# A change to a kernel

A Trainium2 kernel in raw Bass. Each change is traced through the code before it is run; then its result is given, and at the end why.

## The inputs

From the reference program:

~~~python
kernel_name = 'mk_adaln_attn_ffn_d2_seqx_r4_0ed9b6'
~~~

The reference program's inputs, by name, type and shape:

~~~text
x: float32 [4, 512, 512]
fside_BxSxS_0: float32 [4, 512, 512]
cond_512: float32 [4, 128]
L0_cond_w: float32 [512]
L0_cond_u: float32 [512]
L0_attn_Wq: float32 [512, 2048]
L0_attn_Wk: float32 [512, 2048]
L0_attn_Wv: float32 [512, 2048]
L0_attn_Wg: float32 [512, 48]
L0_attn_Wo: float32 [2048, 512]
L0_cond2_w: float32 [512]
L0_cond2_u: float32 [512]
L0_ffn_router_w: float32 [8, 512]
L0_ffn_gate_w: float32 [8, 352, 512]
L0_ffn_up_w: float32 [8, 352, 512]
L0_ffn_down_w: float32 [8, 512, 352]
L1_cond_w: float32 [512]
L1_cond_u: float32 [512]
L1_attn_w_attn: float32 [512, 1536]
L1_attn_b_attn: float32 [1536]
L1_attn_w_proj: float32 [512, 512]
L1_attn_b_proj: float32 [512]
L1_cond2_w: float32 [512]
L1_cond2_u: float32 [512]
L1_ffn_W0: float32 [2048, 512]
L1_ffn_bias0: float32 [2048]
L1_ffn_W1: float32 [512, 2048]
L1_ffn_bias1: float32 [512]
~~~

## The kernel

This version passes the check below. Parts that the changes do not touch are left out, as marked.

~~~python
from contextlib import ExitStack
import numpy as np
import concourse.bass as bass
from concourse import mybir
ALU = mybir.AluOpType
ACT = mybir.ActivationFunctionType
AX = mybir.AxisListType.X
F32 = mybir.dt.float32
F16 = mybir.dt.float16
BF16 = mybir.dt.bfloat16
I32 = mybir.dt.int32
P = 128
B, T, C = 4, 512, 512
CC = C // P
TT = T // P
# ... lines 16 to 22 left out
H0, D0 = 16, 128
NBLK, BLK = 8, 64
WIN = 64
H1, D1 = 16, 32
HPC = P // D1
E, I = 8, 352
# ... lines 29 to 33 left out
WSCALE = 64.0
# ... lines 35 to 47 left out
TILE_SLOT = (0, 1, 3, 2)
# ... lines 49 to 78 left out
class Wkv:
    def __init__(self, k, ctx, name, tiles, slots, raws=1, apart=None, scans=None, decays=None, front=None):
# ... lines 81 to 84 left out
        def sb(n, s):
            return ctx.enter_context(nc.sbuf_tensor(f"{name}_{n}", s, F32))
# ... lines 87 to 121 left out
    def act_log(self, act, u, slot, b, n, stores):
# ... lines 123 to 125 left out
        act.activation(self.nl[slot][:, 1, :], self.backward_sum(u, 0), ACT.Ln,
                       scale=self.constant("omd", b, n)).then_inc(self.s["ln"], 1)
# ... lines 128 to 132 left out
    def pool_ekv(self, pool, tile, u):
        pool.wait_ge(self.s["ek"], u + 1)
        pool.tensor_tensor(self.ekv[:], self.ek[:], self.kt[tile][:], ALU.mult).then_inc(self.s["ekv"], 1)
    def pool_eukv(self, pool, tile, u):
        pool.wait_ge(self.s["euk"], u + 1)
        pool.tensor_tensor(self.eukv[:], self.euk[:], self.kt[tile][:], ALU.mult).then_inc(self.s["eukv"], 1)
# ... lines 139 to 164 left out
    def dve_euk(self, dve, u, b, n):
# ... lines 166 to 168 left out
        dve.tensor_scalar(self.euk[:], self.raw(u)[:], self.constant("eu", b, n), self.constant("cap", b, n),
                          ALU.mult, ALU.min).then_inc(s["euk"], 1)
# ... lines 171 to 181 left out
    def dve_forward_ek(self, dve, u, b, n):
# ... lines 183 to 186 left out
        dve.tensor_tensor_scan(self.forward_sums(u)[:, 0, :], self.decay(b, n), self.ek[:], 0.0,
                               ALU.mult, ALU.add).then_inc(s["scan"], 1)
    def dve_forward_ekv(self, dve, u, b, n):
        s = self.s
        dve.wait_ge(s["ekv"], u + 1)
        dve.tensor_tensor_scan(self.forward_sums(u)[:, 1, :], self.decay(b, n), self.ekv[:], 0.0,
                               ALU.mult, ALU.add).then_inc(s["scan"], 1)
        dve.wait_ge(s["scan"], u * 2 + 2)
        dve.tensor_scalar(self.tail[:], self.forward_sums(u)[:, :, T - 1], self.constant("beyond", b, n), None,
                          ALU.mult).then_inc(s["tail"], 1)
    def dve_backward(self, dve, u, b, n, m):
        s = self.s
        if m == 0:
            dve.wait_ge(s["tail"], u + 1)
            if not (isinstance(u, int) and u == 0):
                dve.wait_ge(s["ln" if self.apart is None else "den"], u)
                dve.wait_ge(s["num"], u)
        dve.tensor_tensor_scan(self.backward_sum(u, m)[:, ::-1], self.decay(b, n, not self.in_front(u)),
                               self.forward_sums(u)[:, m, ::-1], self.tail[:, m:m + 1],
                               ALU.mult, ALU.add).then_inc(s["back"], 1)
# ... lines 207 to 217 left out
def wkv_setup(k):
# ... lines 219 to 222 left out
    with ExitStack() as tmp:
        def sb(n, s):
            return tmp.enter_context(nc.sbuf_tensor("ws_" + n, s, F32))
# ... lines 226 to 231 left out
        with nc.Block() as block:
# ... lines 233 to 238 left out
            def _(act):
# ... lines 240 to 243 left out
                act.activation(dk[:], ew[:], ACT.Exp, scale=-1.0).then_inc(act_step, 1)
# ... lines 245 to 271 left out
class RouterInput:
    def __init__(self, k, ctx):
        def sb(n, s):
            return ctx.enter_context(k.nc.sbuf_tensor(n, s, F32, side="right"))
        k.yr = sb("router_y", [P, B, CC, T])
        k.logits = sb("router_logits", [P, NT, E])
        k.top = sb("router_top", [P, NT, 8])
def layer0_attn(k):
    nc, d = k.nc, k.d
    G = H0 // CC
    HEADS = B * H0
    GROUPS = B * CC
    with ExitStack() as ctx:
        def sb(n, s, dt=F32):
            return ctx.enter_context(nc.sbuf_tensor("a0_" + n, s, dt))
        zeros = sb("zeros", [P, C])
        wraw = k.yr[:, 1].rearrange("p c n -> p (c n)")[:, 0:3 * CC * D0].rearrange(
            "p (m c n) -> p m c n", m=3, c=CC)
        wr = sb("wr", [P, CC, E])
        w16 = sb("w16", [P, 2, 2, 3, CC, D0], F16)
        wo16 = sb("wo16", [P, 2, CC, G, C], F16)
# ... lines 293 to 324 left out
        wo_raw = (acc, k.yr[:, 0])
        banks = ctx.enter_context(nc.psum_tensor("ps0_s", [P, 3, 512], F32))
        ps = [banks[:, i, :] for i in range(3)]
        psq = [ctx.enter_context(nc.psum_tensor(f"ps0_q{i}", [P, 512], F32)) for i in range(2)]
# ... lines 329 to 349 left out
        def cols(t, j, lo=0, hi=None):
            bank, c0 = score_columns0(j)
            hi = P * (j + 1) if hi is None else hi
            return t[bank][:, c0 + lo:c0 + hi] if isinstance(t, list) else t[:, bank, c0 + lo:c0 + hi]
        def win(t, j):
            return cols(t, j, max(0, P * j - WIN))
        def wcols(t, j):
            lo = 0 if j else WIN
            return t[:, j, lo:] if len(t.shape) == 3 else t[:, lo:]
        def window_exp(j):
            return {0: pso[:, 0:P], 3: pso[:, P:P + 3 * BLK], 2: pso[:, P + 3 * BLK:], 1: ewn1[:]}[j]
        def wo_piece(m):
            return wo_raw[min(m // G, 1)][:, m % G, :]
# ... lines 363 to 370 left out
        kept = nc.dram_tensor("wqkv0_split", [H0] + list(w16.shape[:1]) + list(w16.shape[2:]), F16)
# ... lines 372 to 374 left out
        def slot_of(p):
            return p // H0, p // G, p % G
        def has_next(p):
            return p < HEADS - H0
        def output_of(p):
            return p - (G + 2) if p >= G + 2 else None
        def late_piece(p):
            return {2: 8, 3: 9, 4: 10, 5: 11, 8: 12, 9: 13, 10: 14, 11: 15}.get(p)
        LATE = (B - 1) * CC
        OUTPUTS = GROUPS * CC
        def late_of(p):
            m = p - (HEADS - H0)
            return m if 0 <= m < LATE else None
        def late_terms(m):
            if m < LATE:
                return (yf[:], wkv.kt[0][:]) if m % 2 else (wkv.nl[0][:, 0, :], wkv.nl[0][:, 1, :])
            t = (wkv.nl[0], ra, rb, wkv.nl[1])[m - LATE]
            return t[:, 0, :], t[:, 1, :]
        def late_loaded(m):
            return (terms_loaded[m % 2], 32 * (m // 2 + 1)) if m < LATE else (terms_loaded[2 + m - LATE], 32)
        def out_bank(n):
            return {OUTPUTS - 4: psq[1][:], OUTPUTS - 3: ps[0], OUTPUTS - 2: ps[1]}.get(n, psv[:])
        with nc.Block() as block:
            @block.sync
            def _(sp):
                def weights(h):
                    src = d["wqkv0"][h].rearrange("p k c n -> p k c n")
                    sp.dma_start(wraw[:], src).then_inc(s["wraw"], 16)
                def keep(h):
                    sp.dma_start(kept[h], w16[:, h % 2]).then_inc(s[f"w_kept{h % 2}"], 16)
                def fetch(g):
                    sp.wait_ge(s["vproj"], g - 1)
                    sp.dma_start(w16[:, g % 2], kept[g % H0]).then_inc(s[f"w_ready{g % 2}"], 16)
# ... lines 408 to 439 left out
                def wo_load(c):
                    sp.dma_start(wo_raw[min(c, 1)][:], d["wo"][:, c * G:(c + 1) * G]).then_inc(s[f"wo_raw{min(c, 1)}"], 16)
# ... lines 442 to 448 left out
                sp.dma_start(wr[:], d["router"]).then_inc(s["router"], 16)
# ... lines 450 to 454 left out
                sp.wait_ge(s["wo_lo"], G)
                for co in range(CC):
                    residual(0, co)
                sp.wait_ge(s["wo_lo"], 2 * G)
                wo_load(2)
                for p in range(HEADS):
# ... lines 461 to 463 left out
                    if p + 1 < H0:
                        sp.wait_ge(s[f"w_ready{(p + 1) % 2}"], ready(p + 1))
# ... lines 466 to 468 left out
                    elif p + 1 < HEADS:
                        if p + 1 == H0:
                            for parity in range(2):
                                sp.wait_ge(s[f"w_kept{parity}"], 16 * (H0 // 2))
                        fetch(p + 1)
                    if p == 6:
                        sp.wait_ge(s["wo_lo"], 3 * G)
# ... lines 476 to 481 left out
                    if late_of(p) is not None:
                        if p == HEADS - H0:
                            sp.wait_ge(s["yf"], B * CC)
                            sp.wait_ge(s["ylo"], B * CC)
                            sp.wait_ge(wkv.stored[1], 16 * LATE)
                        late_load(late_of(p))
                sp.wait_ge(s["y"], LATE)
# ... lines 489 to 498 left out
            def _(pool):
# ... lines 500 to 516 left out
                def y_low(b, c):
                    n = b * CC + c
                    pool.wait_ge(s["yhi"], n + 1)
                    pool.tensor_tensor(y16[b % 2][:, 1, c, :], yf[:], y16[b % 2][:, 0, c, :],
                                       ALU.subtract).then_inc(s["ylo"], 1)
                def o_low(g):
                    group, i = divmod(g, G)
                    pool.wait_ge(s["o_hi"], g + 1)
                    pool.tensor_tensor(o16[:, group % 2, 1, i, :], of[:], o16[:, group % 2, 0, i, :],
                                       ALU.subtract).then_inc(s["o_lo"], 1)
                def split(h):
                    pool.wait_ge(s["whi"], h + 1)
                    pool.tensor_tensor(w16[:, h % 2, 1], wraw[:], w16[:, h % 2, 0],
                                       ALU.subtract).then_inc(s[f"w_ready{h % 2}"], 16)
                def wo_low(m):
                    pool.wait_ge(s["wo_hi"], m + 1)
                    pool.tensor_tensor(wo16[:, 1, m // G, m % G, :], wo_piece(m), wo16[:, 0, m // G, m % G, :],
                                       ALU.subtract).then_inc(s["wo_lo"], 1)
                def rope(g, n):
                    out = kk[:, NBLK:] if n else q[:]
                    pool.wait_ge(s["swapped"], g * 2 + n + 1)
                    pool.tensor_tensor(rb[:, n, :], rb[:, n, :], rot[:, 2 * n + 1, :],
                                       ALU.mult).then_inc(s["roped"], 1)
# ... lines 540 to 543 left out
                def qk_low(g):
                    pool.wait_ge(s["q_hi"], g + 1)
                    pool.tensor_tensor(q16[:, g % 2, 1], q[:], q16[:, g % 2, 0], ALU.subtract).then_inc(s["qk_lo"], 1)
                    pool.wait_ge(s["k_hi"], g + 1)
                    pool.tensor_tensor(k16[:, g % 2, 1], kk[:], k16[:, g % 2, 0], ALU.subtract).then_inc(s["qk_lo"], 1)
# ... lines 549 to 551 left out
                pool.tensor_tensor(wg16[:, 1], wg[:], wg16[:, 0], ALU.subtract).then_inc(s["wg_lo"], 1)
                split(0)
                for c in range(1, CC):
                    wkv.pool_prepare(pool, c % 2, c)
                    wo_low(2 * c - 2)
                    y_low(0, c - 1)
                    wo_low(2 * c - 1)
                    if c == 1:
                        split(1)
                y_low(0, CC - 1)
                for m in range(2 * CC - 2, 2 * G):
                    wo_low(m)
                wkv.pool_prepare(pool, 0, next_unit(0))
                for p in range(LAST):
# ... lines 566 to 572 left out
                    if i == 1 and p < HEADS:
                        wkv.pool_prepare(pool, 1, this_unit(it))
                    if i == 3 and p + 1 < HEADS - H0:
                        wkv.pool_prepare(pool, 0, next_unit(it + 1))
                    if 1 <= p <= HEADS:
# ... lines 578 to 587 stand in the diff
                o_low(HEADS - 1)
            @block.scalar
            def _(act):
                def split(h):
# ... lines 592 to 601 stand in the diff
                    act.wait_ge(s["wo64"], m + 1)
                    act.activation(wo16[:, 0, m // G, m % G, :], wo_piece(m), ACT.Copy).then_inc(s["wo_hi"], 1)
                def y_log(n):
                    out = front_sg if n < CC else sg[:]
                    act.wait_ge(s["x_loaded"], n * 16 + 16)
                    if n:
                        act.wait_ge(s["yf"], n)
                    act.activation(out, xc[:], ACT.Exp, scale=-1.0).then_inc(s["sig_step"], 1)
                    act.wait_ge(s["sig_step"], n + 1)
                    act.activation(out, out, ACT.Ln, bias=1.0).then_inc(s["sig"], 1)
                def late_log(m):
                    n = B * CC + m
                    b, c = divmod(m, CC)
                    if m < LATE:
                        act.wait_ge(s["x_loaded"], n * 16 + 16)
                    else:
                        act.wait_ge(s["acc"], OUTPUTS - CC + c + 1)
                    y = k.yr[:, b, c, :]
                    act.activation(y, xc[:] if m < LATE else acc[:, c, :], ACT.Exp,
                                   scale=-1.0).then_inc(s["sig_step"], 1)
                    act.wait_ge(s["sig_step"], n + 1)
                    act.activation(y, y, ACT.Ln, bias=1.0).then_inc(s["sig"], 1)
                def late_invert(m):
                    y = k.yr[:, m // CC, m % CC, :]
                    act.wait_ge(s["lsum"], B * CC + m + 1)
                    act.activation(y, y, ACT.Exp, scale=-1.0).then_inc(s["inv"], 1)
                def y_invert(n):
                    out = front_sg if n < CC else sg[:]
                    act.wait_ge(s["lsum"], n + 1)
                    act.activation(out, out, ACT.Exp, scale=-1.0).then_inc(s["inv"], 1)
                def y_high(b, c):
                    act.wait_ge(s["yf"], b * CC + c + 1)
                    act.activation(y16[b % 2][:, 0, c, :], yf[:], ACT.Copy).then_inc(s["yhi"], 1)
# ... lines 635 to 639 left out
                act.activation(wg[:], wg[:], ACT.Copy, scale=WSCALE).then_inc(s["wg64"], 1)
                act.wait_ge(s["wg64"], 1)
                act.activation(wg16[:, 0], wg[:], ACT.Copy).then_inc(s["wg_hi"], 1)
# ... lines 643 to 654 left out
                def swap(g, n):
                    act.wait_ge(s["cosed"], g * 2 + n + 1)
                    act.activation(rb[0:64, n, :], psq[n][64:P, :], ACT.Copy)
                    act.activation(rb[64:P, n, :], psq[n][0:64, :], ACT.Copy).then_inc(s["swapped"], 1)
                def gates(b):
                    act.wait_ge(s["gates_raw"], b + 1)
                    act.activation(gate_raw[:], psv[:, 0:TT * 3 * H0].rearrange("p (t n) -> p t n", t=TT), ACT.Exp,
                                   scale=-1.0 / WSCALE).then_inc(s["gates_step"], 1)
# ... lines 663 to 665 left out
                    act.activation(gate_raw[:], gate_raw[:], ACT.Exp, scale=-1.0).then_inc(s["gates_sig"], 1)
                def exps(g):
                    for bank, tiles in BANK_TILES0:
# ... lines 669 to 672 left out
                        for j in tiles:
                            n = TILE_SLOT[j]
                            act.activation(cols(ps, j), cols(ps, j), ACT.Exp, bias=nmax[:, 0, j:j + 1],
                                           accum_out=sums[:, 1, n:n + 1]).then_inc(s["expd"], 1)
                            act.activation(window_exp(j), wcols(sw, j), ACT.Exp, bias=nmax[:, 1, j:j + 1],
                                           scale=-1.0, accum_out=sums[:, 2, n:n + 1]).then_inc(s["expd"], 1)
                def take_v(g):
                    act.wait_ge(s["vproj"], g + 1)
                    act.activation(v[:, g % 2].rearrange("p t n -> p (t n)"), psv[:], ACT.Copy,
                                   scale=1.0 / WSCALE).then_inc(s["v_sb"], 1)
                def qk_high(g):
# ... lines 684 to 686 left out
                    act.activation(q16[:, g % 2, 0], q[:], ACT.Copy).then_inc(s["q_hi"], 1)
                    act.wait_ge(s["ksum"], g + 1)
                    act.activation(k16[:, g % 2, 0], kk[:], ACT.Copy).then_inc(s["k_hi"], 1)
                def turn(g):
                    for m in range(3):
                        act.wait_ge(s["turned"], g * 3 + m + 1)
                        w = 256 if m == 2 else 512
                        act.activation(tt_[:, m, 0:w], ps[m][:, 0:w], ACT.Copy).then_inc(s["t_sb"], 1)
                def take_o(g):
                    group, i = divmod(g, G)
# ... lines 697 to 699 left out
                    act.activation(of[:], pso[:], ACT.Copy).then_inc(s["of"], 1)
                    act.wait_ge(s["of"], g + 1)
                    act.activation(o16[:, group % 2, 0, i, :], of[:], ACT.Copy).then_inc(s["o_hi"], 1)
                for p in range(LAST):
# ... lines 704 to 706 left out
                    if p % H0 == 2 and p < HEADS:
# ... lines 708 to 711 left out
                        take_v(p - 1)
                        qk_high(p - 1)
                    if i == 0 and has_next(p):
                        y_log((b + 1) * CC + it % CC)
# ... lines 716 to 721 stand in the diff
                        nb, _, n = next_at(it)
                        wkv.act_log(act, next_unit(it), 0, nb, n, 0)
                    if i == 2 and p + G < HEADS:
                        nb, nc_, _ = this_at(it + 1)
                        wkv.act_load(act, 1, nb, nc_, this_unit(it) + 1)
                    if i == 3 and has_next(p):
                        y_high(b + 1, it % CC)
                    if i == 3 and p < HEADS:
# ... lines 730 to 738 stand in the diff
                        turn(p - 2)
                    if i == 3 and p < HEADS:
                        wkv.act_store(act, this_unit(it), 1, 1, it // CC, it % CC)
                    if p < HEADS:
# ... lines 743 to 761 stand in the diff
                def gates(b):
                    if b:
                        pe.wait_ge(s["acc"], output_of(b * H0 + 1) + 1)
                    else:
                        pe.wait_ge(s["v_sb"], 1)
                    for t in range(TT):
                        at = TILE_SLOT[t] * 48
                        for c in range(CC):
                            for n, (yp, wp) in enumerate(PARTS):
                                mm = pe.matmul(psv[:, at:at + 48], y16[b % 2][:, yp, c, t * P:(t + 1) * P],
                                               wg16[:, wp, c, :], start=c + n == 0, stop=c == CC - 1 and n == 2)
                    mm.then_inc(s["gates_raw"], 1)
                def project(g):
                    b = g // H0
                    if g % H0 == 0:
                        pe.wait_ge(s["ylo"], b * CC + CC)
                    pe.wait_ge(s[f"w_ready{g % 2}"], ready(g))
                    for n in range(2):
                        if g:
                            pe.wait_ge(s["swapped"], (g - 1) * 2 + n + 1)
                        for c in range(CC):
                            for m, (yp, wp) in enumerate(PARTS):
                                mm = pe.matmul(psq[n][:], w16[:, g % 2, wp, n, c, :], y16[b % 2][:, yp, c, :],
                                               start=c + m == 0, stop=c == CC - 1 and m == 2)
                        mm.then_inc(s["qproj"], 1)
                def project_v(g):
                    b = g // H0
                    for t in range(TT):
                        for c in range(CC):
                            for m, (yp, wp) in enumerate(PARTS):
                                mm = pe.matmul(psv[:, t * D0:(t + 1) * D0], y16[b % 2][:, yp, c, t * P:(t + 1) * P],
                                               w16[:, g % 2, wp, 2, c, :], start=c + m == 0, stop=c == CC - 1 and m == 2)
                    mm.then_inc(s["vproj"], 1)
                def scores(g):
                    pe.wait_ge(s["qk_lo"], g * 2 + 2)
                    for bank, tiles in BANK_TILES0:
                        for j in tiles:
                            lead = NBLK if bank else 0
                            for m, (qp, kp) in enumerate(PARTS):
                                pe.matmul(cols(ps, j, -lead), q16[:, g % 2, qp, j * P:(j + 1) * P],
                                          k16[:, g % 2, kp, NBLK - lead:NBLK + P * (j + 1)], start=m == 0, stop=False)
                            mm = pe.matmul(cols(ps, j, P * j), k.ident_b[:], k.causal_b[:],
                                           start=False, stop=True)
                        if bank == 1:
                            for m, (qp, kp) in enumerate(PARTS):
                                mm = pe.matmul(ps[1][:, 0:NBLK], q16[:, g % 2, qp, 3 * P:4 * P], k16[:, g % 2, kp, 0:NBLK],
                                               start=m == 0, stop=m == 2)
                        mm.then_inc(s["scores"], 1)
                def turn(g):
                    for bank, tiles in ((0, (0,)), (1, (1, 3)), (2, (2,))):
                        if bank == 0:
                            pe.wait_ge(s["p"], g * TT + TT)
                        for m in tiles:
                            _, c0 = turned_columns(m)
                            for j in range(m, TT):
                                mm = pe.transpose(ps[bank][:, c0 + (j - m) * P:c0 + (j - m + 1) * P],
# ... lines 818 to 828 left out
                def output(n):
                    group, co = divmod(n, CC)
                    c = group % CC
                    if co == 0:
                        pe.wait_ge(s["o_lo"], group * G + G)
                        if group < CC:
                            pe.wait_ge(s["wo_lo"], group * G + G)
                    if n:
                        pe.wait_ge(s["acc"], n)
                    output_heads(n, 0, G)
                def output_heads(n, lo, hi):
                    group, co = divmod(n, CC)
                    c = group % CC
                    for h in range(lo, hi):
                        for m, (op, wp) in enumerate(PARTS):
                            mm = pe.matmul(out_bank(n), wo16[:, wp, c, h, co * P:(co + 1) * P], o16[:, group % 2, op, h, :],
                                           start=h + m == 0, stop=h == G - 1 and m == 2)
                    if hi == G:
                        mm.then_inc(s["out_ps"], 1)
                def logits(b):
                    pe.wait_ge(s["y"], b * CC + CC)
                    for t in range(TT):
                        for c in range(CC):
                            mm = pe.matmul(psq[0][:, (b * TT + t) * E:(b * TT + t + 1) * E],
                                           k.yr[:, b, c, t * P:(t + 1) * P], wr[:, c, :], start=c == 0, stop=c == CC - 1)
                    mm.then_inc(s["logits_ps"], 1)
                pe.wait_ge(s["wg_lo"], 1)
                for p in range(LAST):
                    b, it, i = slot_of(p)
                    if p % H0 == 2 and p < HEADS:
                        gates(b)
                    if p >= 2:
                        scores(p - 2)
                    if 1 <= p <= HEADS:
                        if output_of(p - 1) is not None:
                            pe.wait_ge(s["acc"], output_of(p - 1) + 1)
                        if p % H0 == 2:
                            pe.wait_ge(s["gates_step"], b * 2 + 1)
                        project_v(p - 1)
                    if p < HEADS:
                        project(p)
# ... lines 870 to 882 stand in the diff
                        turn(p - 2)
                        values(p - 2)
                for n in (OUTPUTS - 3, OUTPUTS - 2):
                    output_heads(n, 0, G - 1)
                pe.wait_ge(s["o_lo"], HEADS)
                for n in (OUTPUTS - 4, OUTPUTS - 3, OUTPUTS - 2):
# ... lines 889 to 895 stand in the diff
                    terms = front_sg if n < CC else sg[:]
                    dve.wait_ge(s["sig"], n + 1)
                    dve.wait_ge(wkv.s["ln"], u + 1)
                    guarded_log(dve, terms, wkv.nl[0][:, 1, :], terms).then_inc(s["lsum"], 1)
                def late_sum(m):
                    y = k.yr[:, m // CC, m % CC, :]
                    dve.wait_ge(s["sig"], B * CC + m + 1)
                    if m < LATE + CC - 1:
                        dve.wait_ge(*late_loaded(m))
                    else:
                        dve.wait_ge(wkv.s["ln"], 2 * GROUPS)
                        dve.wait_ge(wkv.s["num"], 2 * GROUPS)
                    guarded_log(dve, y, late_terms(m)[1], y).then_inc(s["lsum"], 1)
                def late_condition(m):
                    b, c = divmod(m, CC)
                    y = k.yr[:, b, c, :]
                    dve.wait_ge(s["inv"], B * CC + m + 1)
                    conditioned(dve, y, late_terms(m)[0], wkv.constant("fomd", b, c * LAYERS + 1),
                                y).then_inc(s["y"], 1)
                def take_logits(lo, hi):
                    dve.wait_ge(s["logits_ps"], hi)
                    at = slice(lo * TT, hi * TT)
                    dve.tensor_copy(k.logits[:, at, :], psq[0][:, lo * TT * E:hi * TT * E].rearrange(
                        "p (t e) -> p t e", e=E)).then_inc(s["logits"], 1)
                    dve.wait_ge(s["logits"], 1 if lo == 0 else 2)
                    for i in range(lo * TT, hi * TT):
                        dve.max(k.top[:, i, :], k.logits[:, i, :])
                def condition(n):
                    b, c = divmod(n, CC)
                    dve.wait_ge(s["inv"], n + 1)
                    if n:
# ... lines 927 to 947 left out
                def gates(b):
# ... lines 949 to 952 left out
                    dve.tensor_tensor(gate[:, :, 0, :], gate[:, :, 0, :],
                                      seen[:].unsqueeze(1).to_broadcast([P, H0, TT]), ALU.mult).then_inc(s["gates"], 1)
                def rope(g, n):
# ... lines 956 to 958 left out
                    dve.tensor_tensor(ra[:, n, :], psq[n][:], rot[:, 2 * n, :], ALU.mult).then_inc(s["cosed"], 1)
# ... lines 960 to 963 left out
                def softmax(g, between):
                    b, h = divmod(g, H0)
                    c = g * CMP_STEPS
                    products = (None, ps[1][:, 0:2 * NBLK].rearrange("p (t m) -> p t m", t=2),
                                ps[2][:, 0:2 * (P + NBLK)].rearrange("p (t m) -> p t m", t=2)[:, :, 0:NBLK])
                    for bank, tiles in BANK_TILES0:
                        dve.wait_ge(s["scores"], g * 3 + bank + 1)
                        for j in tiles:
                            dve.tensor_reduce(nmax[:, 0, j:j + 1], cols(ps, j), AX, ALU.max, negate=True)
                            i = dve.tensor_tensor_reduce(out=wcols(sw, j), in0=win(ps, j), in1=wcols(wmask, j),
                                                         scale=-1.0, scalar=3.0e38, op0=ALU.add, op1=ALU.min,
                                                         accum_out=nmax[:, 1, j:j + 1])
                        if bank:
                            slots = slice(4 - 2 * bank, 6 - 2 * bank)
                            i = dve.scalar_tensor_tensor(out=sc[:, slots], in0=products[bank], scalar=1.0 / BLK,
                                                         in1=cmask[:, slots], op0=ALU.mult, op1=ALU.add)
# ... lines 980 to 983 left out
                    dve.tensor_tensor(sc2[:], sc[:], cmax.unsqueeze(2).to_broadcast([P, TT, NBLK]),
                                      ALU.subtract).then_inc(s["cmp_step"], 1)
# ... lines 986 to 993 left out
                    dve.tensor_tensor(coef[:], rsum, gate[:, h], ALU.mult).then_inc(s["cmp_step"], 1)
                    dve.wait_ge(s["cmp_step"], c + 5)
                    dve.tensor_tensor(pc[:], ec, coef[:, 0, :].unsqueeze(2).to_broadcast([P, TT, NBLK]),
                                      ALU.mult).then_inc(s["coef"], 1)
                    dve.wait_ge(s["coef"], g + 1)
                    for j in (3, 2, 1, 0):
                        n = TILE_SLOT[j]
                        dve.scalar_tensor_tensor(
                            out=cols(pt, j).rearrange("p (m n) -> p m n", n=BLK),
                            in0=cols(ps, j).rearrange("p (m n) -> p m n", n=BLK), scalar=coef[:, 1, n:n + 1],
                            in1=pc[:, n, 0:2 * (j + 1)].unsqueeze(2).to_broadcast([P, 2 * (j + 1), BLK]),
                            op0=ALU.mult, op1=ALU.add).then_inc(s["p_step"], 1)
                    for n, j in enumerate((3, 2, 1, 0)):
# ... lines 1007 to 1012 stand in the diff
                    dve.wait_ge(acc_loaded[co], 16 * (group // CC + 1))
                    if group % CC:
                        dve.wait_ge(s["acc"], n - CC + 1)
                    dve.scalar_tensor_tensor(out=acc[:, co, :], in0=out_bank(n), scalar=1.0 / WSCALE, in1=acc[:, co, :],
                                             op0=ALU.mult, op1=ALU.add).then_inc(s["acc"], 1)
                for p in range(LAST):
# ... lines 1019 to 1027 left out
                    def between():
                        if 1 <= p <= HEADS:
                            sum_keys(p - 1)
                        if p % H0 == 2 and p < HEADS:
# ... lines 1032 to 1041 left out
                        if i == 3 and p + 1 < HEADS - H0:
                            nb, _, n = next_at(it + 1)
                            wkv.dve_prepare(dve, next_unit(it + 1), nb, n)
                    if p >= 2:
                        softmax(p - 2, between)
                    else:
                        between()
# ... lines 1049 to 1056 stand in the diff
                        condition((b + 1) * CC + it % CC)
                    if late_of(p - 1) is not None:
# ... lines 1059 to 1071 stand in the diff
class ExpertWeights:
    def __init__(self, k, ctx):
        self.gate_up = ctx.enter_context(k.nc.sbuf_tensor("gate_up", [P, E, 2, CC, I], F32))
        self.down = ctx.enter_context(k.nc.sbuf_tensor("down", [P, E, KI, C], F32))
        self.loaded = [k.sem(f"expert_loaded{e}") for e in range(E)]
# ... lines 1077 to 1093 left out
def moe_route(k, w):
    nc, d = k.nc, k.d
    with ExitStack() as ctx:
        def sb(n, s, dt=F32):
            return ctx.enter_context(nc.sbuf_tensor("mr_" + n, s, dt))
        rows = sb("rows", [P, NT, C])
        logits, top = k.logits, k.top
# ... lines 1101 to 1124 left out
        with nc.Block() as block:
# ... lines 1126 to 1151 left out
            def _(act):
                act.preload_act_table_set("natural_log_exp_and_others")
                def take_rows(b):
                    for t in range(TT):
                        act.wait_ge(s["rows_ps"], b * TT + t + 1)
                        act.activation(rows[:, b * TT + t, :], pst[t][:], ACT.Copy).then_inc(s["rows"], 1)
# ... lines 1158 to 1182 left out
            def _(dve):
# ... lines 1184 to 1189 left out
                dve.tensor_tensor(diff[:], top[:, :, 1], top[:, :, 0], ALU.subtract).then_inc(s["math"], 1)
# ... lines 1191 to 1217 left out
def moe_experts(k, w, w1):
    nc, d = k.nc, k.d
    with ExitStack() as ctx:
        def sb(n, s, dt=F32):
            return ctx.enter_context(nc.sbuf_tensor("me_" + n, s, dt))
# ... lines 1223 to 1247 left out
        with nc.Block() as block:
# ... lines 1249 to 1335 left out
            def _(act):
                def take_x(j):
                    act.wait_ge(s["x_ps"], j + 1)
                    act.activation(xT[:, j % 2, :], psx[:], ACT.Copy).then_inc(s["xT"], 1)
                def sigmoid(j):
# ... lines 1341 to 1343 left out
                    act.activation(sg[:], psg[:, 0:I], ACT.Exp, scale=-1.0).then_inc(s["sig_step"], 1)
# ... lines 1345 to 1347 left out
                    act.activation(sg[:], sg[:], ACT.Exp, scale=-1.0).then_inc(s["sig"], 1)
# ... lines 1349 to 1376 left out
            def _(dve):
                dve.memset(a[:], 0.0).then_inc(s["a_pad"], 1)
                dve.wait_ge(s["a_pad"], 1)
                def mul(j):
                    dve.wait_ge(s["sig"], j + 1)
                    dve.tensor_tensor(gs[:], sg[:], psg[:, 0:I], ALU.mult).then_inc(s["gated"], 1)
                    dve.wait_ge(s["gated"], j + 1)
                    dve.wait_ge(s["up"], j + 1)
                    dve.tensor_tensor(a[:, j % 2, 0:I], gs[:], psu[:, 0:I], ALU.mult).then_inc(s["a"], 1)
# ... lines 1386 to 1419 left out
class Layer1Weights:
    KINDS = 3
    def __init__(self, k, ctx):
        self.k = k
        self.w16 = []
        self.s = {n: k.sem("w1_" + n) for n in ("raw", "w64", "whi", "wlo")}
# ... lines 1426 to 1436 left out
    def act_split(self, act, raw, p):
        act.wait_ge(self.s["raw"], p * 16 + 16)
        act.activation(raw[:], raw[:], ACT.Copy, scale=WSCALE).then_inc(self.s["w64"], 1)
        act.wait_ge(self.s["w64"], p + 1)
        act.activation(self.part(p, 0), raw[:], ACT.Copy).then_inc(self.s["whi"], 1)
    def pool_low(self, pool, raw, p):
        pool.wait_ge(self.s["whi"], p + 1)
        pool.tensor_tensor(self.part(p, 1), raw[:], self.part(p, 0), ALU.subtract).then_inc(self.s["wlo"], 1)
# ... lines 1445 to 1454 left out
def layer1_attn(k, w, early):
    nc, d = k.nc, k.d
    with ExitStack() as ctx:
        def sb(n, s, dt=F32):
            return ctx.enter_context(nc.sbuf_tensor("a1_" + n, s, dt))
        for n in range(CC // 2, CC):
            w.add(ctx, n, "left")
        w16 = w.w16
# ... lines 1463 to 1494 left out
        ps = [[ctx.enter_context(nc.psum_tensor(f"ps1_{a}{i}", [P, 512], F32)) for i in range(3)] for a in range(2)]
        pso = ctx.enter_context(nc.psum_tensor("ps1_o", [P, 512], F32))
        psp = ctx.enter_context(nc.psum_tensor("ps1_p", [P, 512], F32))
# ... lines 1498 to 1504 left out
        SCALE = float(np.float32(1.0) / np.sqrt(np.float32(D1)))
# ... lines 1506 to 1519 left out
        def cols(t, j, lo=0, hi=None):
            bank, c0 = score_columns(j)
            hi = P * (j + 1) if hi is None else hi
# ... lines 1523 to 1541 left out
        with nc.Block() as block:
            @block.sync
            def _(sp):
# ... lines 1545 to 1582 left out
                def batch(b, first):
                    for q in range(CC):
# ... lines 1585 to 1600 left out
                        if q == 2 and not final(b):
                            sp.wait_ge(s["vproj"], b * CC + CC)
# ... lines 1603 to 1630 left out
            def _(pool):
                def y_low(c, n):
                    pool.wait_ge(s["yhi"], n + 1)
                    y = y_of(n)
                    pool.tensor_tensor(y[:, 1, c, :], yf_of(n), y[:, 0, c, :], ALU.subtract).then_inc(s["ylo"], 1)
                def v_low(n, q):
                    pool.wait_ge(s["vhi"], n + 1)
                    pool.tensor_tensor(v16[:, q % 2, 1], vf[:], v16[:, q % 2, 0], ALU.subtract).then_inc(s["vlo"], 1)
                def qk_low(n, kind):
                    pool.wait_ge(s["k_hi" if kind else "q_hi"], n + 1)
                    pool.tensor_tensor(qk16[:, kind, 1], qkf[:, kind], qk16[:, kind, 0],
                                       ALU.subtract).then_inc(s["qk_low"], 1)
# ... lines 1643 to 1648 left out
                def wp_low(c):
                    pool.wait_ge(s["wp_hi"], c + 1)
                    pool.tensor_tensor(wp16[:, 1, c], wp_raw, wp16[:, 0, c], ALU.subtract).then_inc(s["wp_lo"], 1)
# ... lines 1652 to 1667 left out
                def batch(b, first):
                    for q in range(CC):
# ... lines 1670 to 1692 left out
                        if final(b):
                            pool.wait_ge(s["f_hi"], q + 1)
                            pool.tensor_tensor(early.w0[:, 1, q], wp_raw, early.w0[:, 0, q],
                                               ALU.subtract).then_inc(s["f_lo"], 1)
# ... lines 1697 to 1708 left out
            def _(act):
                def y_log(n, side):
# ... lines 1711 to 1716 left out
                    act.activation(sg[:, side, :], x, ACT.Exp, scale=-1.0).then_inc(s["sig_step"], 1)
                    act.wait_ge(s["sig_step"], n + 1)
                    act.activation(sg[:, side, :], sg[:, side, :], ACT.Ln, bias=1.0).then_inc(s["sig"], 1)
                def y_invert(n, side):
                    act.wait_ge(s["lsum"], n + 1)
                    act.activation(sg[:, side, :], sg[:, side, :], ACT.Exp, scale=-1.0).then_inc(s["inv"], 1)
                def y_high(c, n):
                    act.wait_ge(s["yf"], n + 1)
                    act.activation(y_of(n)[:, 0, c, :], yf_of(n), ACT.Copy).then_inc(s["yhi"], 1)
                def take_q(n, q):
                    act.wait_ge(s["qproj"], n + 1)
                    act.activation(qkf[:, 0], psp[:], ACT.Identity, bias=bq[:, q:q + 1],
                                   scale=SCALE / WSCALE).then_inc(s["q"], 1)
                    act.wait_ge(s["q"], n + 1)
                    act.activation(qk16[:, 0, 0], qkf[:, 0], ACT.Copy).then_inc(s["q_hi"], 1)
                def take_k(n, q):
                    act.wait_ge(s["kproj"], n + 1)
                    act.activation(qkf[:, 1], psp[:], ACT.Identity, bias=bqk[:, 1, q:q + 1],
                                   scale=1.0 / WSCALE).then_inc(s["k"], 1)
                    act.wait_ge(s["k"], n + 1)
                    act.activation(qk16[:, 1, 0], qkf[:, 1], ACT.Copy).then_inc(s["k_hi"], 1)
                def v_high(n, q):
                    act.wait_ge(s["vf"], n + 1)
                    act.activation(v16[:, q % 2, 0], vf[:], ACT.Copy).then_inc(s["vhi"], 1)
                def ot_high(n, q):
                    act.wait_ge(s["ot_ps"], n + 1)
                    act.activation(ot16[:, 0, q, :], psp[:], ACT.Copy).then_inc(s["ot_hi"], 1)
# ... lines 1744 to 1750 left out
                def turned_high(h, i):
                    for bank, width in ((0, 512), (1, 512), (2, 256)):
                        act.wait_ge(s["turned"], h * 3 + bank + 1)
                        act.activation(t16[:, i % 2, 0, bank, 0:width], ps[i % 2][bank][:, 0:width],
                                       ACT.Copy).then_inc(s["thi"], 1)
# ... lines 1756 to 1768 left out
                def split_piece(p):
                    if p < CC * w.KINDS:
                        w.act_split(act, raw, p)
                    else:
                        c = p - CC * w.KINDS
                        act.wait_ge(s["wp_raw"], c * 16 + 16)
                        act.activation(wp_raw, wp_raw, ACT.Copy, scale=WSCALE).then_inc(s["wp64"], 1)
                        act.wait_ge(s["wp64"], c + 1)
                        act.activation(wp16[:, 0, c], wp_raw, ACT.Copy).then_inc(s["wp_hi"], 1)
                def ff_log(c):
                    act.wait_ge(s["f_x"], c * 32 + 32)
                    act.activation(sg[:, 0, :], xc[:], ACT.Exp, scale=-1.0).then_inc(s["f_step"], 1)
                    act.wait_ge(s["f_step"], c + 1)
                    act.activation(sg[:, 0, :], sg[:, 0, :], ACT.Ln, bias=1.0).then_inc(s["f_sig"], 1)
                def ff_invert(c):
                    act.wait_ge(s["f_lsum"], c + 1)
                    act.activation(sg[:, 0, :], sg[:, 0, :], ACT.Exp, scale=-1.0).then_inc(s["f_inv"], 1)
# ... lines 1786 to 1789 left out
                def ff_split(c):
                    act.wait_ge(s["f_raw"], c * 16 + 16)
                    act.activation(wp_raw, wp_raw, ACT.Copy, scale=WSCALE).then_inc(s["f_64"], 1)
                    act.wait_ge(s["f_64"], c + 1)
                    act.activation(early.w0[:, 0, c], wp_raw, ACT.Copy).then_inc(s["f_hi"], 1)
# ... lines 1795 to 1871 left out
                act.activation(ot16[:, 0, CC - 1, :], psp[:], ACT.Copy).then_inc(s["ot_hi"], 1)
# ... lines 1873 to 1877 left out
            def _(pe):
# ... lines 1879 to 1897 left out
                def project_v(n, q):
# ... lines 1899 to 1906 left out
                    mm.then_inc(s["vproj"], 1)
# ... lines 1908 to 1950 left out
                def output(co, bank=psp):
                    for c in range(CC):
                        for n, (op, wpart) in enumerate(PARTS):
                            mm = pe.matmul(bank[:], wp16[:, wpart, c, co * P:(co + 1) * P], ot16[:, op, c, :],
                                           start=c + n == 0, stop=c == CC - 1 and n == 2)
                    mm.then_inc(s["proj"], 1)
# ... lines 1957 to 2040 left out
            def _(dve):
# ... lines 2042 to 2087 left out
                def output(b, co, bank=psp):
                    dve.wait_ge(s["proj"], b * CC + co + 1)
                    if co == 0:
                        dve.wait_ge(s["biased"], b * 2 + 2)
                    dve.scalar_tensor_tensor(out=x3[:, co, :], in0=bank[:], scalar=1.0 / WSCALE,
                                             in1=x3[:, co, :], op0=ALU.mult, op1=ALU.add).then_inc(s["x3"], 1)
# ... lines 2094 to 2194 left out
def layer1_ffn(k, w, early):
    nc, d = k.nc, k.d
    with ExitStack() as ctx:
        def sb(n, s, dt=F32):
            return ctx.enter_context(nc.sbuf_tensor("f_" + n, s, dt))
# ... lines 2200 to 2235 left out
        with nc.Block() as block:
# ... lines 2237 to 2281 left out
            def _(act):
# ... lines 2283 to 2296 left out
                def logs(b):
                    for c in range(CC):
                        u = (b - FIRST) * CC + c
                        act.wait_ge(wkv.s["den"], u + 1)
                        act.activation(nl[:, c, 1, :], nl[:, c, 1, :], ACT.Ln,
                                       scale=wkv.constant("omd", *unit(u))).then_inc(wkv.s["ln"], 1)
                def gelu(b, n):
                    act.wait_ge(s["hid"], b * NF + n + 1)
                    act.activation(h[:, n, :], psh[n % 4][:], ACT.Gelu, bias=b0[:, n:n + 1],
                                   scale=1.0 / WSCALE).then_inc(s["gelu"], 1)
                def output(b, co):
                    act.wait_ge(s["e_ps"], b * CC + co + 1)
                    if co >= 2 or b:
                        act.wait_ge(s["xo"], b * CC + co - 1)
                    act.activation(e16[:, co % 2, :], pse[co % 2][:], ACT.Identity, bias=b1[:, co:co + 1],
                                   scale=1.0 / WSCALE).then_inc(s["e16"], 1)
# ... lines 2313 to 2327 left out
                act.sem_inc(s["hi"], 1)
# ... lines 2329 to 2414 left out
                dve.sem_inc(s["lo"], 1)
# ... lines 2416 to 2429 left out
def rotation():
# ... lines 2431 to 2435 left out
    scale = np.float32(D0 ** -0.5)
# ... lines 2437 to 2497 left out
~~~

## The check

Each version is built for the chip and then run in the instruction-level simulator with its race detector on. The run must end, and the outputs must be finite and agree with the reference within bounds. A version can fail by a data race, a semaphore race, a deadlock, NaN or inf, wrong values, a read of memory that it has not written, or a refusal by the build. The simulator fills memory that was never written with NaN and refuses most reads of bytes that still belong to an earlier tile.

## Change 1, to the kernel above

~~~diff
--- before.py
+++ after.py
@@ -578,10 +578,6 @@
                         qk_low(p - 1)
                     if i == 3 and has_next(p):
                         y_low(b + 1, it % CC)
-                    if 2 <= p + 1 < H0:
-                        split(p + 1)
-                    if late_piece(p) is not None:
-                        wo_low(late_piece(p))
                     if p < HEADS:
                         rope(p, 0)
                         rope(p, 1)
@@ -592,10 +588,15 @@
                     act.wait_ge(s["wraw"], h * 16 + 16)
                     act.activation(wraw[:], wraw[:], ACT.Copy, scale=WSCALE).then_inc(s["w64"], 1)
                     act.wait_ge(s["w64"], h + 1)
-                    if h >= 2:
-                        act.wait_ge(s["vproj"], h - 1)
-                        act.wait_ge(s[f"w_kept{h % 2}"], 16 * (h // 2))
                     act.activation(w16[:, h % 2, 0], wraw[:], ACT.Copy).then_inc(s["whi"], 1)
+                def scaled_high(h):
+                    act.wait_ge(s["wraw"], h * 16 + 16)
+                    act.wait_ge(s["vproj"], h - 1)
+                    act.wait_ge(s[f"w_kept{h % 2}"], 16 * (h // 2))
+                    act.activation(w16[:, h % 2, 0], wraw[:], ACT.Copy, scale=WSCALE).then_inc(s["whi"], 1)
+                def scaled_wo_high(m):
+                    act.wait_ge(s[f"wo_raw{min(m // G, 1)}"], 16 * (m // G))
+                    act.activation(wo16[:, 0, m // G, m % G, :], wo_piece(m), ACT.Copy, scale=WSCALE).then_inc(s["wo_hi"], 1)
                 def wo_high(m):
                     act.wait_ge(s[f"wo_raw{min(m // G, 1)}"], 16 if m < G else 16 * (m // G))
                     act.activation(wo_piece(m), wo_piece(m), ACT.Copy, scale=WSCALE).then_inc(s["wo64"], 1)
@@ -716,6 +717,8 @@
                         if p + G < HEADS - H0:
                             nb, nc_, _ = next_at(it + 1)
                             wkv.act_load(act, 0, nb, nc_, next_unit(it) + 1)
+                    if late_of(p - 2) is not None:
+                        late_invert(late_of(p - 2))
                     if late_of(p - 1) is not None:
                         late_log(late_of(p - 1))
                     if i == 1 and has_next(p):
@@ -730,9 +733,9 @@
                         nb, nc_, n = this_at(it)
                         wkv.act_log(act, this_unit(it), 1, nb, n, it)
                     if 2 <= p + 1 < H0:
-                        split(p + 1)
+                        scaled_high(p + 1)
                     if late_piece(p) is not None:
-                        wo_high(late_piece(p))
+                        scaled_wo_high(late_piece(p))
                     if p < HEADS:
                         swap(p, 0)
                     if p >= 2:
@@ -743,19 +746,18 @@
                         swap(p, 1)
                     if i == 0 and p < HEADS:
                         wkv.act_prepare(act, 1, this_unit(it), it + 3)
-                    if late_of(p - 2) is not None:
-                        late_invert(late_of(p - 2))
                     if i == 1 and has_next(p):
                         y_invert((b + 1) * CC + it % CC)
                     if i == 2 and p + 2 < HEADS - H0:
                         wkv.act_prepare(act, 0, next_unit(it + 1), it + 4)
                 take_o(HEADS - 1)
                 act.wait_ge(s["q_sb"], HEADS * 2)
-                for c in range(CC):
+                for c in range(CC - 1):
                     late_log(LATE + c)
-                    if c:
-                        late_invert(LATE + c - 1)
-                late_invert(LATE + CC - 1)
+                late_invert(LATE)
+                late_log(LATE + CC - 1)
+                for c in range(1, CC):
+                    late_invert(LATE + c)
             @block.tensor
             def _(pe):
                 PARTS = ((0, 0), (0, 1), (1, 0))
@@ -870,13 +872,8 @@
                     if output_of(p) is not None:
                         pe.wait_ge(s["v_sb"], min(p, HEADS))
                         output(output_of(p))
-                    if p == HEADS:
-                        pe.wait_ge(s["router"], 16)
+                    if p == HEADS + 1:
                         pe.wait_ge(s["swapped"], HEADS * 2)
-                        logits(0)
-                        logits(1)
-                    if p == HEADS + 1:
-                        logits(2)
                         pe.wait_ge(s["o_lo"], HEADS - 1)
                         output_heads(OUTPUTS - 4, 0, G - 1)
                     if p >= 2:
@@ -889,7 +886,9 @@
                     output_heads(n, G - 1, G)
                 pe.wait_ge(s["acc"], OUTPUTS - 4)
                 output_heads(OUTPUTS - 1, 0, G)
-                logits(B - 1)
+                pe.wait_ge(s["router"], 16)
+                for b in range(B):
+                    logits(b)
             @block.vector
             def _(dve):
                 def log_sum(n, u):
@@ -1007,6 +1006,15 @@
                         dve.wait_ge(s["p_step"], g * TT + n + 1)
                         dve.scalar_tensor_tensor(out=win(pt, j), in0=window_exp(j), scalar=coef[:, 2, TILE_SLOT[j]:TILE_SLOT[j] + 1],
                                                  in1=win(pt, j), op0=ALU.mult, op1=ALU.add).then_inc(s["p"], 1)
+                def scaled_low(h):
+                    dve.wait_ge(s["whi"], h + 1)
+                    dve.scalar_tensor_tensor(out=w16[:, h % 2, 1], in0=wraw[:], scalar=WSCALE, in1=w16[:, h % 2, 0],
+                                             op0=ALU.mult, op1=ALU.subtract).then_inc(s[f"w_ready{h % 2}"], 16)
+                def scaled_wo_low(m):
+                    dve.wait_ge(s["wo_hi"], m + 1)
+                    dve.scalar_tensor_tensor(out=wo16[:, 1, m // G, m % G, :], in0=wo_piece(m), scalar=WSCALE,
+                                             in1=wo16[:, 0, m // G, m % G, :], op0=ALU.mult,
+                                             op1=ALU.subtract).then_inc(s["wo_lo"], 1)
                 def output(n):
                     group, co = divmod(n, CC)
                     dve.wait_ge(s["out_ps"], n + 1)
@@ -1049,8 +1057,12 @@
                     if p < HEADS:
                         rope(p, 0)
                         rope(p, 1)
+                    if 2 <= p + 1 < H0:
+                        scaled_low(p + 1)
                     if output_of(p) is not None:
                         output(output_of(p))
+                    if late_piece(p) is not None:
+                        scaled_wo_low(late_piece(p))
                     if i == 1 and has_next(p):
                         log_sum((b + 1) * CC + it % CC, next_unit(it))
                     if i == 2 and has_next(p):
@@ -1059,13 +1071,17 @@
                         late_sum(late_of(p - 1))
                     if late_of(p - 2) is not None:
                         late_condition(late_of(p - 2))
+                for c in range(CC - 1):
+                    output(OUTPUTS - CC + c)
+                late_sum(LATE)
+                late_sum(LATE + 1)
+                output(OUTPUTS - 1)
+                late_sum(LATE + 2)
+                late_condition(LATE)
+                late_sum(LATE + CC - 1)
+                for c in range(1, CC):
+                    late_condition(LATE + c)
                 take_logits(0, B - 1)
-                for c in range(CC):
-                    output(OUTPUTS - CC + c)
-                    if c:
-                        late_condition(LATE + c - 1)
-                    late_sum(LATE + c)
-                late_condition(LATE + CC - 1)
                 take_logits(B - 1, B)
 EARLY = 4
 EARLY_PIECES = 6
~~~

### Trace

1. The hunks in order.
 - Pool: `split(p + 1)` and `wo_low(late_piece(p))` leave its loop.
 - ACT: `split` loses its h >= 2 waits. `scaled_high` and `scaled_wo_high` are new (w16, wo16, `whi`, `wo_hi`).
 - ACT loop: `late_invert` moves ahead of `late_log`; the scaled calls replace the old ones; the tail is reordered.
 - PE: `logits(0..2)` leave p == HEADS and HEADS + 1, the `router` wait moves, and all four `logits` run last, into psq[0].
 - DVE: `scaled_low` and `scaled_wo_low` are new and called in the loop (`w_ready`, `wo_lo`).
 - DVE tail: outputs, late sums and late conditions are reordered, and `take_logits(0, B - 1)` moves behind every `late_condition`.

2. Values of the scaled split. The old path stored 64·raw in wraw, then hi = fp16(64·raw) and lo = 64·raw − hi. The new ACT line uses `scale=WSCALE` on wraw, and DVE computes raw·64 − hi with ALU.mult then ALU.subtract. Multiplying by 64 is exact in fp32 here, so hi and lo match. The operands are SBUF fp32 and fp16 with an immediate scalar, and each pair has one shape: [P,3,CC,D0] for w16, [P,C] for wo16. DVE computes in fp32 internally. The numbers agree.

3. Can w16 be overwritten too early? For h = 2, `scaled_high` waits wraw 48, vproj 1 and w_kept0 16. For h = 8 it waits vproj 7 and w_kept0 64; for h = 15, vproj 14 and w_kept1 112. `scaled_low` waits whi h+1, so it inherits those waits. Slot h%2 was last used by head h−2, whose `project_v` gives vproj h−1. Its readers are ordered.

4. Semaphore `w_ready0`: Pool raises it to 16 for h = 0, DVE to 32 for h = 2, later a DMA. DVE's increment follows whi 3, which follows vproj 1, which follows PE's wait on head 0's value. The writers are chained, so no wait can be met by the wrong increment. For `wo_lo`, Pool gives 1..8 and DVE 9..16. Piece 8 needs wo_raw1 at 32, which comes from `wo_load(2)` after `sp.wait_ge(s["wo_lo"], 2 * G)`. That is chained too. `w64` and `wo64` stop at 2 and 8; the printed waits on them run only for h 0..1 and m 0..7.

5. Does DVE's new wait on `whi` close a cycle? At p = 7, DVE does rope(7,0) and rope(7,1), then waits whi 9. ACT reaches `scaled_high(8)` before `swap(7, 0)`. It needs vproj 7, which PE issues as `project_v(6)` before `project(7)`, and wraw for head 8, loaded after head 7 is ready (the SP lines around that load are partly left out). None needs DVE beyond its rope at p = 7. `scaled_wo_low` waits wo_hi from the same ACT pass. Pieces 8..11 are done at p = 2..5, ahead of `output` group 2 at p = 14; pieces 12..15 at p = 8..11, ahead of group 3 at p = 18. No cycle shows.

6. The moved `late_invert`: for m = 0 it runs at ACT p = 50 and waits lsum 17. DVE produces that with `late_sum(0)` at p = 49, after ACT's `late_log(0)` at p = 49. For m = 11 it is p = 61 against 60. `late_condition(m)` sits after `late_sum(m + 1)` on DVE, and neither needs a later ACT trip. The order is satisfiable.

7. The tail, by hand. DVE runs outputs 60, 61, 62. ACT `late_log(12)`, (13), (14) need acc 61, 62, 63. DVE sums 12 and 13, then output 63. PE issues that into psv once acc reaches 60, which is met. DVE sums 14, and conditions 12 after ACT's `late_invert(12)` (lsum 29). ACT `late_log(15)` needs acc 64, already reached. DVE sums 15, ACT inverts 13..15, DVE conditions 13..15, and y reaches 16. No deadlock.

8. First write of psq[0] by logits: PE waits `swapped` 128 at p = HEADS + 1, earlier on its queue. Each swap itself waits for cosed, so both the ACT and DVE reads of the last projection have finished. That reuse closes.

9. Is the DVE read of psq[0] kept apart from the PE writes? The columns are (b·TT + t)·E, so logits(0..2) fill 0..95 and logits(3) fills 96..127, all in one 2 KiB bank and on all 128 partitions. `take_logits(0, 3)` waits `logits_ps` 3 and copies `psq[0][:, 0:96]`. After incrementing to 3, PE enters `logits(3)`, whose only wait is `pe.wait_ge(s["y"], 16)`.

10. What made y = 16 safe before? In the old order DVE ran `take_logits(0, B - 1)` ahead of `late_condition(15)`, so PE's wait for y 16 put `logits(3)` behind that copy. In the new order `late_condition(15)` comes first and the copy afterwards. The wait for y 16 now says nothing about the copy. No PE wait on `logits` is printed, and logits_ps 3 orders only the first three batches ahead of DVE. The copy and the 16 matmuls of `logits(3)` have no order in either direction.

11. Does timing keep them apart by chance? logits(0..2) need only y 4, 8 and 12, all reached in the loop, so PE can finish them and stand at y 16 while DVE still conditions 13..15. The y = 16 increment then releases PE just as DVE comes to its copy. Overlap is the expected schedule. The Trainium skill's PSUM page says a TensorE write and a VectorE read in one bank × quadrant collide even at disjoint columns, and the hardware does not arbitrate.

12. Weighing: the split handover, the semaphores and the tail's waits close on the printed lines. The unordered pair in bank psq[0], DVE's copy of columns 0..95 against PE's `logits(3)`, stays open on every schedule as far as ordering goes. The bytes are disjoint, so the fault rests on the check counting bank conflicts, as its race class does. The forecast is a data race reported there.

Verdict before the run: it fails with a data race (chance of passing: 17 in 100).

### Result

The version failed with a data race.

~~~text
PsumBankConflict: PSUM bank conflict (core 0): DVE READ(ps0_q0) and the earlier PE WRITE(ps0_q0) both use PSUM bank 3, partitions 0-31, and nothing orders them: the earlier instruction is PE instruction #7737 and engine DVE is only synchronized with PE instructions through #7728.
Prior Instruction I-13489 :  PE Matmult out=[dt.float32@ps0_q0_set+112:[[512, 128], [1, 8]]] in=[dt.float32@a0_wr_set:[[32, 128], [1, 8]], dt.float32@router_y_set+6400:[[8192, 128], [1, 128]]] start_tensor_calc=True stop_tensor_calc=False tile_size=(128, 128) tile_position=(0, 0) 
Current Instruction I-17641 : DVE TensorCopy wait:S[a0_logits_ps]>=3 out=[dt.float32@router_logits_set:[[128, 128], [1, 96]]] in=[dt.float32@ps0_q0_set:[[512, 128], [1, 96]]]  update:S[a0_logits]++1
~~~

## Trying a fix

Step 10 found this fault. The message's DVE TensorCopy is the 96-column read in `take_logits(0, B - 1)`; PE #7737, writing `ps0_q0` from column 112, is in `logits(3)`. DVE's `logits_ps` 3 covers PE only through #7728. PE must wait for that copy's own increment of `logits`.

~~~diff
--- before.py
+++ after.py
@@ -888,6 +888,8 @@
                 output_heads(OUTPUTS - 1, 0, G)
                 pe.wait_ge(s["router"], 16)
-                for b in range(B):
+                for b in range(B - 1):
                     logits(b)
+                pe.wait_ge(s["logits"], 1)
+                logits(B - 1)
             @block.vector
             def _(dve):
~~~

The copy raises `logits` to 1, so the last 16 matmuls follow it. It needs only `logits_ps` 3, given before PE's new wait, so no cycle arises. The increment to 2 needs `logits_ps` 4 and is thus ordered after that wait. The late conditions had already been passed when the fault was reported; a second fault could remain, for example in the last copy or in left-out lines, but passing is likely. Chance of passing: 93 in 100.

The patched version passed the check.

The run confirms that waiting for `logits` 1 closes the reported conflict; the patched version was not run on a chip. The patch cures the fault with one edge from the copy to `logits(B - 1)` and keeps the change's DVE order. By the printed lines, calling `take_logits(0, B - 1)` ahead of the last `late_condition` would also do; that version was not run.

## Why change 1 failed

The rule comes from the message and from the Trainium skill's PSUM page: a TensorE write and a VectorE read of one bank and quadrant must be ordered.

Before the change, DVE issued the copy ahead of the last `late_condition`, which protected it.

The hardware raises `PSUM_COLLISION`, and colliding reads mostly return wrong data. A chip is harmed whenever the two overlap; not run on one.

The trace in hindsight. The forecast of a data race was right. Step 10 decided it: the wait for y 16 "now says nothing about the copy". Step 9's columns, 0..95 against 96..127, recount correctly.

Step 6 has one false sentence: "`late_condition(m)` sits after `late_sum(m + 1)` on DVE". At m = 11 it runs in the loop at p = 61, while `late_sum(12)` comes after the loop. Nothing follows from it.

Step 11's "Overlap is the expected schedule" is a timing guess. The message proves missing order and does not measure overlap. Step 5 leans on left-out lines: the SP load it names, and the DVE rope waits.

The result settles the ordering doubt of steps 9 to 12. Steps 2 to 8 get support from the patched version, which passed with those lines kept.

To carry over. When a tail is reordered, check for each PSUM bank whether a read or write moved behind a semaphore increment that had ordered it before another engine's use of the bank; disjoint columns in one bank and quadrant do not help.
